# A change to a kernel

A Trainium2 kernel in raw Bass. Each change is traced through the code before it is run; then its result is given, and at the end why.

## The inputs

From the reference program:

~~~python
kernel_name = 'mk_decoder_preln_d1_seqx_r4_8a4c88'
~~~

The reference program's inputs, by name, type and shape:

~~~text
x: float32 [4, 1024, 256]
ctx_1024: float32 [4, 154, 256]
L0_attn_W_in: float32 [256, 1024]
L0_attn_conv_w: float32 [512, 4]
L0_attn_conv_b: float32 [512]
L0_attn_W_x: float32 [512, 32]
L0_attn_W_dt: float32 [512, 512]
L0_attn_b_dt: float32 [512]
L0_attn_A_log: float32 [512, 16]
L0_attn_D: float32 [512]
L0_attn_W_out: float32 [512, 256]
L0_xattn_hW: float32 [256, 256]
L0_xattn_hb: float32 [256]
L0_xattn_cW: float32 [256, 256]
L0_xattn_cb: float32 [256]
L0_xattn_qW: float32 [256, 256]
L0_xattn_qb: float32 [256]
L0_xattn_kW: float32 [256, 256]
L0_xattn_kb: float32 [256]
L0_xattn_vW: float32 [256, 256]
L0_xattn_vb: float32 [256]
L0_xattn_oW: float32 [256, 256]
L0_xattn_ob: float32 [256]
L0_ffn_norm_weight: float32 [256]
L0_ffn_gate_weight: bfloat16 [8, 256]
L0_ffn_gate_bias: bfloat16 [8]
L0_ffn_mlp1_weight: bfloat16 [8, 512, 256]
L0_ffn_mlp1_bias: bfloat16 [8, 512]
L0_ffn_mlp2_weight: bfloat16 [8, 256, 256]
L0_ffn_mlp2_bias: bfloat16 [8, 256]
~~~

## The kernel

This version passes the check below. Parts that the changes do not touch are left out, as marked.

~~~python
from contextlib import ExitStack
import concourse.bass as bass
from concourse import mybir
F32 = mybir.dt.float32
BF16 = mybir.dt.bfloat16
U32 = mybir.dt.uint32
ACT = mybir.ActivationFunctionType
ALU = mybir.AluOpType
AX_X = mybir.AxisListType.X
P = 128
HALF = 512
EPS = 1e-5
LIMIT = 7.0
ALPHA = 1.702
STEP_CAP = 30.0
def decoder_layer(nc, t, out):
    B, S, D = t["x"].shape
    DI = t["W_dt"].shape[0]
    N = t["A_log"].shape[1]
    KTAPS = t["conv_w"].shape[1]
    PAD = KTAPS - 1
    E = t["gate_wT"].shape[1]
    I = t["mlp2_wT"].shape[1]
    LK = t["ctxT"].shape[1] // B
    DK, CT, TT = D // P, DI // P, S // P
    NH = S // HALF
    TH = TT // NH
    KEYS = LK // 2
    ALLK = B * LK
    assert NH == 2 and DK == 2 and I == 2 * P and LK % 2 == 0 and KEYS <= P and E * NH == N
    bd = nc.dram_tensor("b_rows", (B * N, S), F32, kind="Internal").ap()
# ... lines 32 to 38 left out
    with ExitStack() as ctx:
        def sb(name, shape, dt=F32):
            return ctx.enter_context(nc.sbuf_tensor(name, shape, dt))
        def sem(name):
            return ctx.enter_context(nc.semaphore(name))
# ... lines 44 to 46 left out
        w_x = sb("w_x", [P, CT, 2 * N])
        conv_w = sb("conv_w_sb", [P, CT, KTAPS])
        chan = sb("chan", [P, 3, CT])
        a_neg = sb("a_neg", [P, CT * N])
        w1 = sb("w1", [P, E * DK * 2 * I], BF16)
        w2 = sb("w2", [P, E * 2 * D])
        bias1 = sb("bias1", [P, E * 4])
        bias2 = sb("bias2", [64, D])
# ... lines 55 to 59 left out
        w_qo = sb("w_qo", [P, DK, D])
        rows = sb("rows", [64, S])
        ident = sb("ident", [P, P])
        ident16 = sb("ident16", [P, P], BF16)
        ones = bias2[0:1, 0:P]
# ... lines 65 to 70 left out
        xc = sb("xc", [P, CT, S])
        dt = sb("dt", [P, CT, S])
        dtu = sb("dtu", [P, CT, S])
        b_bc = sb("b_bc", [P, NH, HALF])
        c_tok = sb("c_tok", [P, TT, N])
# ... lines 76 to 78 left out
        work = sb("work", [P, 10240])
        wbc = sb("wbc", [P, 2, HALF])
        res = sb("res", [P, TH, D])
# ... lines 82 to 89 left out
        h = work[:, 0:4096].rearrange("p (c d t) -> p c d t", c=2, d=CT)
        dbu = work[:, 4096:6144].rearrange("p (r t) -> p r t", r=4)
        ex_g = work[:, 6144:7168].rearrange("p (j t) -> p j t", j=2)
        ex_t = work[:, 7168:8192].rearrange("p (j t) -> p j t", j=2)
# ... lines 94 to 103 stand in the diff
        nf = work[:, 5120:6144].bitcast(BF16).rearrange("p (a d) -> p a d", a=TT)
        o = [6144]
        def small(*shape):
            n = 1
            for extent in shape:
# ... lines 109 to 113 left out
        lg16 = small(TT, E // 2).bitcast(BF16)
        lg, m8, i8f, comb = (small(TT, E) for _ in range(4))
        i8 = small(TT, 8).bitcast(U32)
        tw = small(4, TT)
        tden = small(1, TT)[:, 0, :]
        eq = small(2, TT, E)
        o = [0]
# ... lines 121 to 127 stand in the diff
        vT = ctxT
        fbias = part(4 * DK).rearrange("p (n k) -> p n k", n=4)
        bq = part(DK).rearrange("p (k n) -> p k n", n=1)
        o_row = part(D)
        ob_row = part(D)[0:1, :]
        a_log = part(CT * N)
# ... lines 134 to 145 stand in the diff
        w_fold = sem("w_fold")
        w_late = sem("w_late")
        passed = sem("passed")
        consts = sem("consts")
        shift_set = sem("shift_set")
        act_scaled = sem("act_scaled")
        dve_scaled = sem("dve_scaled")
        fold_ready = sem("fold_ready")
        fold_kept = sem("fold_kept")
        fold_stored = sem("fold_stored")
# ... lines 156 to 159 left out
        b_stored = sem("b_stored")
# ... lines 161 to 170 left out
        act_freed = sem("act_freed")
        dve_freed = sem("dve_freed")
        conv_done = sem("conv_done")
# ... lines 174 to 179 stand in the diff
        dbu_ready = sem("dbu_ready")
        scan_done = sem("scan_done")
        hT_ready = sem("hT_ready")
# ... lines 183 to 185 left out
        l_ready = sem("l_ready")
        t_ready = sem("t_ready")
        neg_ready = sem("neg_ready")
        lin_ready = sem("lin_ready")
        u_ready = sem("u_ready")
        a_ready = sem("a_ready")
        aw_ready = sem("aw_ready")
        p2_ready = sem("p2_ready")
# ... lines 194 to 207 left out
        halves = range(NH)
        jobs_a = ([("T", k, c) for c in halves for k in range(DK)] +
                  [("X", d, c) for d in range(CT) for c in halves] +
                  [("B", 0, c) for c in halves] + [("C", 0, 0)] +
                  [("S", d, c) for d in range(CT) for c in halves])
        jobs_c = ([("Z", d, c) for d in range(CT) for c in halves] +
                  [("Y", d, c) for d in range(CT) for c in halves] +
                  [("O", a, 0) for a in range(TT)] +
                  [("T2", k, c) for c in halves for k in range(DK)] +
                  [("Q", a, 0) for a in range(TT)] +
                  [("PT", k, c) for c in halves for k in range(2)] +
# ... lines 219 to 224 stand in the diff
        index, freed = {}, {}
        for i, job in enumerate(jobs_a + jobs_c):
            mine = job[0] in by_act
            n_freed[mine] += 1
            index[job], freed[job] = i + 1, (mine, n_freed[mine])
        def wait_apart(eng, sem, value):
            eng.wait_ge(sem, value)
            eng.sem_inc(passed, 1)
        def wait_mm(eng, b, job):
            eng.wait_ge(mm_ready, b * n_jobs + index[job])
        def wait_freed(eng, b, job):
            mine, n = freed[job]
            eng.wait_ge(act_freed if mine else dve_freed, b * n_freed[mine] + n)
        def bank_of(job):
            jobs = jobs_a if job in jobs_a else jobs_c
            return ps[:, jobs.index(job) % 8, :]
        FOLD_LOADS = 6 + 1 + 1 + 4
        fold_jobs = ([("WQH", k, 0) for k in range(DK)] + [("c", k, c) for k in range(DK) for c in range(2)] +
                     [("k", k, c) for k in range(DK) for c in range(2)] +
                     [("v", k, c) for k in range(DK) for c in range(2)] +
                     [("KQ", k, c) for k in range(DK) for c in range(2)] +
                     [("KROW", 0, c) for c in range(2)] + [("WQO", k, 0) for k in range(DK)] +
# ... lines 247 to 252 stand in the diff
        def unit(b, hf, it, par, c):
            return b * units_row + hf * (units_row // 2) + it * 4 + par * 2 + c
        def state(b, hf, it, par):
            return b * N + hf * (N // 2) + it * 2 + par
        ITS = N // 4
        DBU_CREDIT, SCAN_CREDIT, HT_CREDIT, AW_CREDIT, A_CREDIT, P2_CREDIT = 8, 4, 2, 4, 2, 4
# ... lines 259 to 279 left out
        def _(sp):
# ... lines 281 to 305 left out
            sp.dma_start(vod.rearrange("(b p) f -> p b f", p=KEYS),
                         vo_all.rearrange("p (b f) -> p b f", b=B)).then_inc(fold_stored, 16)
            sp.dma_start(k_rowd.rearrange("b (o f) -> o b f", o=1), k_row.rearrange("o (b f) -> o b f", b=B)
                         ).then_inc(fold_stored, 16)
            sp.wait_ge(fold_stored, 3 * 16)
            def phase_a(b):
# ... lines 312 to 315 left out
                sp.dma_start(kq[:, :, :], kqd[bass.ds(b * P, P), :].rearrange("p (k f) -> p k f", k=DK)
                             ).then_inc(kv_loaded, 16)
                sp.dma_start(vo[:, :, :], vod[bass.ds(b * KEYS, KEYS), :].rearrange("p (k f) -> p k f", k=2)
# ... lines 319 to 325 stand in the diff
                    wait_apart(sp, out_stored, (bp * 2 + hf) * 16 + STORE_CREDIT)
                    sp.dma_start(res[:, :, :],
                                 x2d[bass.ds(bp * S + hf * HALF, HALF), :].rearrange("(a p) d -> p a d", p=P)
                                 ).then_inc(res_loaded, 16)
                def store_out(hf):
                    wait_apart(sp, out_ready, bp * 2 + hf + 1)
                    sp.dma_start(out_rows[bass.ds(bp * S + hf * HALF, HALF), :].rearrange("(a p) d -> p a d", p=P),
                                 res[:, :, :]).then_inc(out_stored, 16)
# ... lines 334 to 367 left out
        def _(pool):
# ... lines 369 to 373 left out
            pool.memset(ones, 1.0).then_inc(consts, 1)
            pool.memset(minus_half[:, :], -0.5).then_inc(consts, 1)
            pool.iota(iota[:, 0, :], [[1, E]], base=0, channel_multiplier=0,
                      allow_small_or_imprecise_dtypes=True).then_inc(consts, 1)
            pool.wait_ge(consts, 1)
            pool.affine_select(out=ident[:, :], in_=ident[:, :], compare_op=ALU.not_equal, fill=1.0, base=0,
                               pattern=[[-1, P]], channel_multiplier=1).then_inc(consts, 1)
            pool.wait_ge(consts, 5)
            pool.tensor_copy(ident16[:, :], ident[:, :]).then_inc(consts, 1)
            def norm_scale(n):
                pool.wait_ge(ve_ready, n + 1)
                pool.tensor_tensor(rstd[:, :], ve[:, :], minus_half[:, :], ALU.pow).then_inc(rstd_ready, 1)
# ... lines 386 to 393 stand in the diff
                                           ALU.mult).then_inc(dtu_ready, 1)
            def loop(b, bp):
                def weigh(hf, it, par, c):
                    s = unit(bp, hf, it, par, c)
                    if c == 0:
                        pool.wait_ge(wbc_loaded[1 - par], (bp * 2 * ITS + hf * ITS + it) * 16 + 16 * par)
                    wait_apart(pool, p2_ready, s - 5 + P2_CREDIT)
                    pool.wait_ge(a_ready, s - 1 + A_CREDIT)
                    pool.tensor_tensor(ex_a[:, c, :], ex_l[:, c, :], wbc[:, 1 - par, :],
                                       ALU.mult).then_inc(aw_ready, 1)
                def body(hf, it, par, c, first):
                    if b is not None:
                        pool.wait_ge(b_loaded[c], state(b, hf, it, par) * 16 + 16)
                        pool.wait_ge(dtu_ready, b * CT * NH + CT * NH)
                        for d in range(CT):
                            pool.wait_ge(scan_done, unit(b, hf, it, par, c) * CT + d + 1)
                            pool.tensor_tensor(dbu[:, d, :], dtu[:, d, c * HALF:(c + 1) * HALF],
                                               b_bc[:, c, :], ALU.mult).then_inc(dbu_ready, 1)
# ... lines 412 to 421 left out
            def phase_c(b):
                for d in range(CT):
                    for c in halves:
                        wait_freed(pool, b, ("Y", d, c))
                        cols = slice(c * HALF, (c + 1) * HALF)
# ... lines 427 to 433 left out
        def _(act):
            act.sem_inc(g_ready, 1)
            act.sem_inc(l_ready, 1)
            for dst, name in ((qwT, "qWT"), (cwT, "cWT"), (kwT, "kWT"), (vwT, "vWT"), (owT, "oWT")):
                act.dma_start(dst, t[name].rearrange("(k p) f -> p k f", p=P)).then_inc(w_fold, 16)
            act.dma_start(hwb[:, :, 0:D], t["hW"].rearrange("(k p) f -> p k f", p=P)).then_inc(w_fold, 16)
            act.dma_start(hwb[:, :, D:D + 1], t["hb"].rearrange("(k p o) -> p k o", p=P, o=1),
                          allow_slow_non_contiguous=True).then_inc(w_fold, 16)
            act.dma_start(ctxT, t["ctxT"].rearrange("(k p) f -> p k f", p=P)).then_inc(w_fold, 16)
            for i, name in enumerate(("qb", "cb", "kb", "vb")):
                act.dma_start(fbias[:, i, :], t[name].rearrange("(k p) -> p k", p=P),
                              allow_slow_non_contiguous=True).then_inc(w_fold, 16)
            act.dma_start(ob_row, t["ob"].rearrange("(a f) -> a f", a=1)).then_inc(w_fold, 16)
            act.wait_ge(w_early, 9 * 16)
            act.activation(a_neg[:, :], a_log, ACT.Exp).then_inc(act_scaled, 1)
# ... lines 449 to 478 stand in the diff
                    wait_mm(act, b, job)
                    act.activation(xnT[:, k, c * HALF:(c + 1) * HALF], bank_of(job), ACT.Copy
                                   ).then_inc(act_freed, 1)
                def conv_in(d):
                    for c in halves:
                        wait_mm(act, b, ("X", d, c))
                        act.activation(xp[:, d % 2, PAD + c * HALF:PAD + (c + 1) * HALF],
# ... lines 486 to 507 stand in the diff
                    act.wait_ge(shift_set, 3)
                    act.wait_ge(dve_scaled, 5)
                def body(hf, it, par, c):
                    def decay(d):
                        wait_apart(act, scan_done, unit(b, hf, it, par, c) * CT + d + 3)
                        act.activation(ps[:, d % 2, :], dt[:, d, c * HALF:(c + 1) * HALF], ACT.Exp,
                                       scale=a_neg[:, bass.ds(it * 2 + (d * N + hf * (N // 2) + par), 1)]
                                       ).then_inc(exp_ready, 1)
                    def gate_in():
                        wait_apart(act, a_ready, s - 1 + A_CREDIT)
                        wait_apart(act, p1_ready, s * 2 + 1)
                        act.activation(ex_g[:, c, :], ps[:, 4, :], ACT.Relu, scale=-1.0,
                                       bias=bias1[:, bass.ds(col, 1)]).then_inc(g_ready, 1)
                    def linear_in():
                        wait_apart(act, aw_ready, s - 1 + AW_CREDIT)
                        wait_apart(act, p1_ready, s * 2 + 2)
                        act.activation(ex_l[:, c, :], ps[:, 5, :], ACT.Relu, scale=-1.0,
                                       bias=bias1[:, bass.ds(col + 2, 1)]).then_inc(l_ready, 1)
                    def gate_tanh_():
                        wait_apart(act, g_ready, s + 2)
                        act.activation(ex_t[:, c, :], ex_g[:, c, :], ACT.Tanh, scale=-ALPHA / 2,
                                       bias=shift[:, 1:2]).then_inc(t_ready, 1)
                    def negated():
                        wait_apart(act, t_ready, s + 1)
                        act.activation(ex_g[:, c, :], ex_g[:, c, :], ACT.Identity, bias=shift[:, 0:1]
                                       ).then_inc(neg_ready, 1)
                    def linear():
                        wait_apart(act, l_ready, s + 2)
                        act.activation(ex_l[:, c, :], ex_l[:, c, :], ACT.Relu, scale=-1.0,
                                       bias=shift[:, 2:3]).then_inc(lin_ready, 1)
                    if bp is not None:
# ... lines 539 to 549 stand in the diff
                            for c in halves:
                                body(hf, it, par, c)
            def phase_c(b):
                for i, (_, d, c) in enumerate(jobs_c[0:8]):
# ... lines 554 to 562 left out
                for a in range(TT):
                    act.wait_ge(negm_ready, b * TT + a + 1)
                    act.activation(probs[:, a, :], bank_of(("Q", a, 0))[:, 0:LK], ACT.Exp, scale=float(D) ** -0.5,
                                   bias=negm[:, a:a + 1], accum_out=rsum[:, a:a + 1]).then_inc(act_freed, 1)
# ... lines 567 to 589 left out
        def _(dve):
# ... lines 591 to 603 left out
            def norm(b, n, dst, done):
# ... lines 605 to 612 left out
                dve.tensor_scalar(ve[:, :], mv[:, :, 1], EPS, None, ALU.add).then_inc(ve_ready, 1)
                dve.wait_ge(rstd_ready, b * 4 + n + 1)
                for a in range(TT):
                    dve.tensor_scalar(dst[:, a, 0:D], xt[:, a, :], mv[:, a, 0:1], rstd[:, a:a + 1],
                                      ALU.subtract, ALU.mult).then_inc(done, 1)
            def phase_a(b):
                links[0] = 0
                norm(b, 0, xn, xn_ready)
                if isinstance(b, int):
# ... lines 622 to 642 stand in the diff
                        dve.wait_ge(conv_done, base + k)
                        dve.scalar_tensor_tensor(v, xp[:, d % 2, k:k + S], conv_w[:, d, k:k + 1], v,
# ... lines 645 to 679 stand in the diff
                    ta = (1 - c) * TH + a
                    n = it * 2 + (hf * (N // 2) + par - (1 if c == 0 else 0))
                    dve.wait_ge(hT_ready, u * TH + a + 1)
                    dve.scalar_tensor_tensor(stage[:, ta, :], ps[:, 2 + a % 2, :], c_tok[:, ta, bass.ds(n, 1)],
                                             stage[:, ta, :], ALU.mult, ALU.add).then_inc(hT_used, 1)
                def finalize(hf):
                    dve.wait_ge(p2_ready, unit(bp, hf, ITS - 1, 1, 1) + 1 + P2_CREDIT)
                    dve.tensor_copy(mix[:, 0:HALF], ps[:, 6, :])
                    dve.tensor_copy(mix[:, HALF:2 * HALF], ps[:, 7, :]).then_inc(mix_taken, 1)
                    dve.wait_ge(mix_taken, bp * 2 + hf + 2)
                    flat16 = xc16[:, hf * TH:(hf + 1) * TH, :].rearrange("p a d -> p (a d)")
                    dve.tensor_tensor(mix[:, :], mix[:, :], flat16, ALU.add).then_inc(mix_added, 1)
# ... lines 692 to 694 left out
                    dve.tensor_tensor(flat, mix[:, :], flat, ALU.add).then_inc(out_ready, 1)
                    wait_apart(dve, out_ready, bp * 2 + hf + 1)
                def body(hf, it, par, c, first):
                    if b is not None:
                        u = unit(b, hf, it, par, c)
                    if bp is not None:
                        s = unit(bp, hf, it, par, c)
                    for d in range(CT):
                        if b is not None:
                            dve.wait_ge(exp_ready, u * CT + d + 1)
                            dve.wait_ge(dbu_ready, u * CT + d + 1 + DBU_CREDIT)
                            start = 0.0 if c == 0 else h[:, 0, d, HALF - 1:HALF]
# ... lines 707 to 712 stand in the diff
                        if b is not None and not (hf == 0 and first):
                            accumulate(hf, it, par, c, d)
# ... lines 715 to 723 stand in the diff
                    for a in range(TH):
                        accumulate(1, ITS, 0, 0, a)
                if bp is not None:
                    finalize(1)
            def phase_c(b):
                for job in jobs_c[0:8]:
                    _, d, c = job
                    cols = slice(c * HALF, (c + 1) * HALF)
                    dve.wait_ge(gate_tanh, b * CT * NH + d * NH + c + 1)
                    dve.scalar_tensor_tensor(dt[:, d, cols], dt[:, d, cols], 1.0, bank_of(job),
                                             ALU.add, ALU.mult).then_inc(dve_freed, 1)
                for job in jobs_c[8:16]:
                    _, d, c = job
                    cols = slice(c * HALF, (c + 1) * HALF)
# ... lines 738 to 792 left out
                for n in range(2):
                    ins = dve.tensor_tensor(eq[:, n, :, :], eq[:, n, :, :],
                                            tw[:, 2 + n, :].rearrange("p (a o) -> p a o", o=1).broadcast_to([P, TT, E]),
                                            ALU.mult)
                link(b, ins)
                dve.tensor_tensor(comb[:, :, :], eq[:, 0, :, :], eq[:, 1, :, :], ALU.add).then_inc(comb_ready, 1)
                if isinstance(b, int):
                    per_row[0] = links[0]
            over_rows(dve, phase_a, loop, phase_c)
# ... lines 802 to 833 stand in the diff
                return mm
            def free_bank(b, jobs, job):
                i = jobs.index(job)
                if i >= 8:
                    wait_freed(pe, b, jobs[i - 8])
            def transposes(b, job, src, idn, n_norm):
                _, k, c = job
                bank = bank_of(job)
                for a in range(TH):
                    mm = pe.transpose(bank[:, a * P:(a + 1) * P], src[:, c * TH + a, k * P:(k + 1) * P], idn[:, :])
                return mm
            def phase_a(b):
                if not isinstance(b, int):
# ... lines 847 to 853 stand in the diff
                        transposes(b, ("T", k, c), xn, ident, 0).then_inc(mm_ready, 1)
                if isinstance(b, int):
                    pe.wait_ge(w_early, 9 * 16)
                for d in range(CT):
                    for c in halves:
                        job = ("X", d, c)
                        free_bank(b, jobs_a, job)
# ... lines 861 to 877 stand in the diff
                        job = ("S", d, c)
                        free_bank(b, jobs_a, job)
                        product(bank_of(job), [(w_dt[:, k, d * P:(d + 1) * P], xc[:, k, c * HALF:(c + 1) * HALF])
                                               for k in range(CT)]).then_inc(mm_ready, 1)
                wait_freed(pe, b, ("B", 0, NH - 1))
                wait_freed(pe, b, ("S", CT - 1, NH - 1))
            def loop(b, bp):
                if bp is not None:
                    wait_freed(pe, bp, ("CT", 0, NH - 1))
                    pe.wait_ge(dve_scaled, 5)
                def transpose_states(u, c, tiles):
                    for a in tiles:
                        pe.wait_ge(hT_used, u * TH + a + 1)
                        for d in range(CT):
                            mm = pe.transpose(ps[:, 2 + a % 2, d * P:(d + 1) * P],
# ... lines 893 to 900 left out
                def down_product(s, c, col):
                    pe.wait_ge(aw_ready, s + 1 + AW_CREDIT)
                    for a in range(TH):
                        mm = pe.matmul(ps[:, 6 + a // 2, (a % 2) * D:(a % 2 + 1) * D],
                                       ex_a[:, c, a * P:(a + 1) * P], w2[:, bass.ds(col, D)],
                                       start=False, stop=True, skip_group_check=True)
                    mm.then_inc(p2_ready, 1)
                def body(hf, it, par, c, first):
                    if bp is not None:
                        s = unit(bp, hf, it, par, c)
                        wcol = (it * 2 + par) * (DK * 2 * I) + c * P
                        for g, taken in ((0, g_ready), (1, l_ready)):
                            pe.wait_ge(taken, s + 1)
                            for k in range(DK):
                                mm = pe.matmul(ps[:, 4 + g, :], w1[:, bass.ds(wcol + (k * 2 * I + g * I), P)],
                                               nfT[:, k, hf * HALF:(hf + 1) * HALF],
                                               start=(k == 0), stop=(k == DK - 1))
                            mm.then_inc(p1_ready, 1)
# ... lines 919 to 931 stand in the diff
                        transpose_states(u, c, range(2))
                windows(pe, body)
# ... lines 934 to 940 stand in the diff
                    pe.wait_ge(mix_taken, b * 2 + 1)
                for job in jobs_c[0:8]:
                    _, d, c = job
                    product(bank_of(job), [(w_in[:, k, DI + d * P:DI + (d + 1) * P], xnT[:, k, c * HALF:(c + 1) * HALF])
                                           for k in range(DK)]).then_inc(mm_ready, 1)
                for job in jobs_c[8:16]:
                    _, d, c = job
                    free_bank(b, jobs_c, job)
                    for a in range(TH):
                        mm = pe.transpose(bank_of(job)[:, a * P:(a + 1) * P],
# ... lines 951 to 966 left out
                for a in range(TT):
# ... lines 968 to 971 left out
                    dst = bank_of(job)[:, 0:LK]
# ... lines 973 to 1030 left out
    E, I2, D = v[ffn + "mlp1_weight"].shape
# ... lines 1032 to 1054 left out
~~~

## The check

Each version is built for the chip and then run in the instruction-level simulator with its race detector on. The run must end, and the outputs must be finite and agree with the reference within bounds. A version can fail by a data race, a semaphore race, a deadlock, NaN or inf, wrong values, a read of memory that it has not written, or a refusal by the build. The simulator fills memory that was never written with NaN and refuses most reads of bytes that still belong to an earlier tile.

## Change 1, to the kernel above

~~~diff
--- before.py
+++ after.py
@@ -94,10 +94,10 @@
         ex_l = work[:, 8192:9216].rearrange("p (j t) -> p j t", j=2)
         ex_a = work[:, 9216:10240].rearrange("p (j t) -> p j t", j=2)
         xp = dtu[:, :, :].rearrange("p a s -> p (a s)")[:, 0:2 * (PAD + S)].rearrange("p (r s) -> p r s", r=2)
-        conv = work[:, 0:2048].rearrange("p (r t) -> p r t", r=2)
-        tanh = work[:, 2048:4096].rearrange("p (r t) -> p r t", r=2)
-        soft = work[:, 4096:5120].rearrange("p (r t) -> p r t", r=2)
-        b_sb = work[0:N, 5120:6144]
+        soft = work[:, 0:CT * NH * HALF].rearrange("p (r t) -> p r t", r=CT * NH)
+        bc_sb = work[0:2 * N, 4096:4096 + S]
+        TANH_AT = 8192
+        tanh = work[:, TANH_AT:TANH_AT + 2 * S].rearrange("p (r t) -> p r t", r=2)
         probs = work[:, 0:TT * LK].rearrange("p (a k) -> p a k", a=TT)
         probsT = work[:, 2048:4096].rearrange("p (k t) -> p k t", k=2)
         square = work[:, 4096:5120].bitcast(BF16).rearrange("p (a d) -> p a d", a=TT)
@@ -121,7 +121,9 @@
         def part(n):
             o[0] += n
             return work[:, o[0] - n:o[0]]
-        qwT, cwT, kwT, vwT, owT = (part(DK * D).rearrange("p (k f) -> p k f", k=DK) for _ in range(5))
+        qwT, cwT = (res[:, i * 2:i * 2 + 2, :] for i in range(2))
+        kwT, vwT = (b_bc[:, i, :].rearrange("p (k f) -> p k f", k=DK) for i in range(2))
+        owT = part(DK * D).rearrange("p (k f) -> p k f", k=DK)
         hwb = part(DK * (D + 1)).rearrange("p (k f) -> p k f", k=DK)
         wqh = part(DK * D).rearrange("p (k f) -> p k f", k=DK)
         ctxT, cT, kT = (part(DK * ALLK).rearrange("p (k f) -> p k f", k=DK) for _ in range(3))
@@ -134,12 +136,12 @@
         xc_flat = xc[:, :, :].rearrange("p a s -> p (a s)")
         stats = xc_flat[:, S:S + 6 * TT].rearrange("p (a n) -> p a n", n=6)
         mv = xc_flat[:, S + 6 * TT:S + 8 * TT].rearrange("p (a n) -> p a n", n=2)
-        bias1_raw = xc_flat[:, 0:E * 2].bitcast(BF16)
-        bias2_raw = xc_flat[:, P:P + D // 2].bitcast(BF16)
+        bias1_raw = wbc[:, 0, 0:E * 2].bitcast(BF16)
+        bias2_raw = wbc[:, 1, 0:D // 2].bitcast(BF16)
         kq_all = part(DK * ALLK).rearrange("p (b k f) -> p b k f", b=B, k=DK)
         k_row = part(ALLK)[0:1, :]
         vo_all = dt[:, :, :].rearrange("p a s -> p (a s)")[0:KEYS, E * D:E * D + 2 * B * D]
-        assert o[0] <= 10240
+        assert o[0] <= TANH_AT
         w2_raw = dt[:, :, :].rearrange("p a d -> p (a d)")[:, 0:E * D].bitcast(BF16)
         ps = ctx.enter_context(nc.psum_tensor("ps", [P, 8, HALF], F32))
         w_early = sem("w_early")
@@ -174,6 +176,7 @@
         tanh_done = sem("tanh_done")
         xc_ready = sem("xc_ready")
         cap_ready = sem("cap_ready")
+        soft_exp = sem("soft_exp")
         soft_ready = sem("soft_ready")
         dtu_ready = sem("dtu_ready")
         exp_ready = sem("exp_ready")
@@ -219,6 +222,8 @@
                   [("V", a, 0) for a in range(TT)] +
                   [("N", k, c) for c in halves for k in range(DK)] + [("G", 0, 0)] +
                   [("CT", 0, c) for c in halves])
+        jobs_s = jobs_a[-CT * NH:]
+        BATCH = CT * NH - 2
         by_act = ("T", "X", "B", "T2", "Q", "PT", "N", "CT")
         n_jobs = len(jobs_a) + len(jobs_c)
         n_freed = {True: 0, False: 0}
@@ -247,6 +252,7 @@
                      [("OROW", 0, 0)] + [("VO", i, 0) for i in range(2 * B)])
         KCH = ALLK // 2
         assert KCH <= HALF
+        FOLD_BANK = 4 + CT * NH
         def fold_at(job):
             return fold_jobs.index(job) + 1
         units_row = N * NH
@@ -319,7 +325,7 @@
                              ).then_inc(kv_loaded, 16)
                 sp.dma_start(rows[0:1, 0:LK], k_rowd[bass.ds(b, 1), :]).then_inc(kv_loaded, 16)
                 wait_freed(sp, b, ("B", 0, NH - 1))
-                sp.dma_start(bd[bass.ds(b * N, N), :], b_sb).then_inc(b_stored, 16)
+                sp.dma_start(bd[bass.ds(b * N, N), :], bc_sb[0:N, :]).then_inc(b_stored, 16)
                 wait_apart(sp, b_stored, b * 16 + 16)
             def loop(b, bp):
                 def load_res(hf):
@@ -386,8 +392,7 @@
             def phase_a(b):
                 norm_scale(b * 4)
                 pool.memset(xp[:, :, 0:PAD], 0.0).then_inc(pad_ready, 1)
-                for d in range(CT):
-                    for c in halves:
+                for _, d, c in jobs_s[0:BATCH]:
                         wait_freed(pool, b, ("S", d, c))
                         cols = slice(c * HALF, (c + 1) * HALF)
                         pool.tensor_tensor(dtu[:, d, cols], dt[:, d, cols], xc[:, d, cols],
@@ -449,30 +454,32 @@
             act.wait_ge(act_scaled, 1)
             act.activation(a_neg[:, :], a_neg[:, :], ACT.Copy, scale=-1.0).then_inc(act_scaled, 1)
             act.activation(w_out[:, :, :], w_out[:, :, :], ACT.Copy, scale=0.5).then_inc(act_scaled, 1)
-            act.wait_ge(w_fold, (FOLD_LOADS + 1) * 16)
-            for i, (what, k, c) in enumerate(fold_jobs):
-                bank = ps[:, i % 8, :]
-                keys = slice(c * KCH, (c + 1) * KCH)
-                act.wait_ge(fold_ready, i + 1)
-                if what == "WQH":
-                    act.activation(wqh[:, k, :], bank[:, 0:D], ACT.Copy)
-                    last = act.activation(bq[:, k, :], bank[:, D:D + 1], ACT.Identity, bias=fbias[:, 0, k:k + 1])
-                elif what in "ckv":
-                    dst = {"c": cT, "k": kT, "v": vT}[what]
-                    last = act.activation(dst[:, k, keys], bank[:, 0:KCH], ACT.Identity,
-                                          bias=fbias[:, 1 + "ckv".index(what), k:k + 1])
-                elif what == "KQ":
-                    last = act.activation(kq_all[:, c * (B // 2):(c + 1) * (B // 2), k, :],
-                                          bank[:, 0:KCH].rearrange("p (b f) -> p b f", b=B // 2), ACT.Copy)
-                elif what == "KROW":
-                    last = act.activation(k_row[:, keys], bank[0:1, 0:KCH], ACT.Copy)
-                elif what == "WQO":
-                    last = act.activation(w_qo[:, k, :], bank[:, 0:D], ACT.Copy)
-                elif what == "OROW":
-                    last = act.activation(o_row[0:1, :], bank[0:1, 0:D], ACT.Copy)
-                else:
-                    last = act.activation(vo_all[:, k * D:(k + 1) * D], bank[0:KEYS, 0:D], ACT.Copy)
-                last.then_inc(fold_kept, 1)
+            def keep_folded(first, last_one):
+                act.wait_ge(w_fold, (FOLD_LOADS + 1) * 16)
+                for i in range(first, min(last_one, len(fold_jobs))):
+                    what, k, c = fold_jobs[i]
+                    bank = ps[:, (FOLD_BANK + i) % 8, :]
+                    keys = slice(c * KCH, (c + 1) * KCH)
+                    act.wait_ge(fold_ready, i + 1)
+                    if what == "WQH":
+                        act.activation(wqh[:, k, :], bank[:, 0:D], ACT.Copy)
+                        last = act.activation(bq[:, k, :], bank[:, D:D + 1], ACT.Identity, bias=fbias[:, 0, k:k + 1])
+                    elif what in "ckv":
+                        dst = {"c": cT, "k": kT, "v": vT}[what]
+                        last = act.activation(dst[:, k, keys], bank[:, 0:KCH], ACT.Identity,
+                                              bias=fbias[:, 1 + "ckv".index(what), k:k + 1])
+                    elif what == "KQ":
+                        last = act.activation(kq_all[:, c * (B // 2):(c + 1) * (B // 2), k, :],
+                                              bank[:, 0:KCH].rearrange("p (b f) -> p b f", b=B // 2), ACT.Copy)
+                    elif what == "KROW":
+                        last = act.activation(k_row[:, keys], bank[0:1, 0:KCH], ACT.Copy)
+                    elif what == "WQO":
+                        last = act.activation(w_qo[:, k, :], bank[:, 0:D], ACT.Copy)
+                    elif what == "OROW":
+                        last = act.activation(o_row[0:1, :], bank[0:1, 0:D], ACT.Copy)
+                    else:
+                        last = act.activation(vo_all[:, k * D:(k + 1) * D], bank[0:KEYS, 0:D], ACT.Copy)
+                    last.then_inc(fold_kept, 1)
             def phase_a(b):
                 for job in jobs_a[0:4]:
                     _, k, c = job
@@ -486,22 +493,28 @@
                                        bank_of(("X", d, c)), ACT.Copy).then_inc(act_freed, 1)
                 def silu_tanh(d):
                     act.wait_ge(conv_done, b * CT * KTAPS + (d + 1) * KTAPS)
-                    act.activation(tanh[:, d % 2, :], conv[:, d % 2, :], ACT.Tanh).then_inc(tanh_done, 1)
+                    act.activation(tanh[:, d % 2, :], xc[:, d, :], ACT.Tanh).then_inc(tanh_done, 1)
                 conv_in(0)
                 conv_in(1)
                 for d in range(CT):
                     silu_tanh(d)
                     if d + 2 < CT:
                         conv_in(d + 2)
+                    if isinstance(b, int) and d:
+                        keep_folded((d - 1) * 8, d * 8 if d < CT - 1 else len(fold_jobs))
+                if isinstance(b, int):
+                    act.wait_ge(fold_stored, 3 * 16)
                 for c in halves:
                     wait_mm(act, b, ("B", 0, c))
-                    act.activation(b_sb[:, c * HALF:(c + 1) * HALF], bank_of(("B", 0, c))[0:N, :], ACT.Copy
+                    act.activation(bc_sb[:, c * HALF:(c + 1) * HALF], bank_of(("B", 0, c))[0:2 * N, :], ACT.Copy
                                    ).then_inc(act_freed, 1)
-                for i in range(CT * NH):
-                    act.wait_ge(cap_ready, b * CT * NH + i + 1)
-                    act.activation(soft[:, i % 2, :], soft[:, i % 2, :], ACT.Exp).then_inc(soft_ready, 1)
-                    act.wait_ge(soft_ready, b * 2 * CT * NH + 2 * i + 1)
-                    act.activation(soft[:, i % 2, :], soft[:, i % 2, :], ACT.Ln, bias=1.0).then_inc(soft_ready, 1)
+                for batch in (range(BATCH), range(BATCH, CT * NH)):
+                    for i in batch:
+                        act.wait_ge(cap_ready, b * CT * NH + i + 1)
+                        act.activation(soft[:, i, :], soft[:, i, :], ACT.Exp).then_inc(soft_exp, 1)
+                    for i in batch:
+                        act.wait_ge(soft_exp, b * CT * NH + i + 1)
+                        act.activation(soft[:, i, :], soft[:, i, :], ACT.Ln, bias=1.0).then_inc(soft_ready, 1)
                 wait_freed(act, b, ("S", CT - 1, NH - 1))
             def loop(b, bp):
                 if bp is not None:
@@ -539,11 +552,19 @@
                         s = unit(bp, hf, it, par, c)
                         col = it * 8 + (par * 4 + c)
                     expert = (gate_in, linear_in, gate_tanh_, negated, linear) if bp is not None else ()
-                    for i in range(max(CT, len(expert))):
-                        if b is not None and i < CT:
-                            decay(i)
-                        if i < len(expert):
-                            expert[i]()
+                    if b is not None:
+                        decay(0)
+                        decay(1)
+                    for step in expert[0:2]:
+                        step()
+                    if b is not None:
+                        decay(2)
+                    for step in expert[2:3]:
+                        step()
+                    if b is not None:
+                        decay(3)
+                        for step in expert[3:5]:
+                            step()
                 for hf in range(2):
                     with act.Fori(0, ITS) as it:
                         for par in range(2):
@@ -622,21 +643,12 @@
                     dve.wait_ge(w_early, 9 * 16)
                     dve.tensor_scalar(conv_w[:, :, :], conv_w[:, :, :], 0.5, None, ALU.mult).then_inc(dve_scaled, 1)
                     dve.tensor_scalar(chan[:, 0, :], chan[:, 0, :], 0.5, None, ALU.mult).then_inc(dve_scaled, 1)
-                    dve.wait_ge(w_late, 7 * 16)
-                    dve.tensor_scalar(w2[:, :], w2_raw, -0.5, None, ALU.mult).then_inc(dve_scaled, 1)
-                    dve.tensor_copy(bias2[32:32 + E, :], bias2_raw[32:32 + E, :]).then_inc(dve_scaled, 1)
-                    dve.tensor_scalar(bias1[:, :], bias1_raw[:, :], -1.0, LIMIT, ALU.mult, ALU.add
-                                      ).then_inc(dve_scaled, 1)
-                    dve.wait_ge(dve_scaled, 5)
-                    dve.wait_ge(consts, 6)
-                    dve.wait_ge(fold_stored, 3 * 16)
+                    dve.wait_ge(dve_scaled, 2)
                 def convolve(d):
                     wait_freed(dve, b, ("X", d, NH - 1))
                     if d == 0:
                         dve.wait_ge(pad_ready, b + 1)
-                    if d >= 2:
-                        dve.wait_ge(xc_ready, b * CT + d - 1)
-                    v, base = conv[:, d % 2, :], b * CT * KTAPS + d * KTAPS
+                    v, base = xc[:, d, :], b * CT * KTAPS + d * KTAPS
                     dve.tensor_scalar(v, xp[:, d % 2, 0:S], conv_w[:, d, 0:1], chan[:, 0, d:d + 1],
                                       ALU.mult, ALU.add).then_inc(conv_done, 1)
                     for k in range(1, KTAPS):
@@ -645,35 +657,48 @@
                                                  ALU.mult, ALU.add).then_inc(conv_done, 1)
                 def silu(d):
                     dve.wait_ge(tanh_done, b * CT + d + 1)
-                    dve.scalar_tensor_tensor(xc[:, d, :], tanh[:, d % 2, :], 1.0, conv[:, d % 2, :],
+                    dve.scalar_tensor_tensor(xc[:, d, :], tanh[:, d % 2, :], 1.0, xc[:, d, :],
                                              ALU.add, ALU.mult).then_inc(xc_ready, 1)
                 convolve(0)
                 for d in range(CT):
                     if d + 1 < CT:
                         convolve(d + 1)
                     silu(d)
+                if isinstance(b, int):
+                    dve.wait_ge(w_late, 7 * 16)
+                    dve.tensor_scalar(w2[:, :], w2_raw, -0.5, None, ALU.mult).then_inc(dve_scaled, 1)
+                    dve.tensor_copy(bias2[32:32 + E, :], bias2_raw[32:32 + E, :]).then_inc(dve_scaled, 1)
+                    dve.tensor_scalar(bias1[:, :], bias1_raw[:, :], -1.0, LIMIT, ALU.mult, ALU.add
+                                      ).then_inc(dve_scaled, 1)
+                    dve.wait_ge(dve_scaled, 5)
+                    dve.wait_ge(fold_stored, 3 * 16)
                 wait_mm(dve, b, ("C", 0, 0))
-                dve.tensor_copy(c_tok[:, :, :].rearrange("p a n -> p (a n)"),
-                                bank_of(("C", 0, 0))[:, 0:TT * N]).then_inc(dve_freed, 1)
+                dve.tensor_copy(c_tok[:, :, :],
+                                bank_of(("C", 0, 0)).rearrange("p (a n) -> p a n", n=2 * N)[:, 0:TT, N:2 * N]
+                                ).then_inc(dve_freed, 1)
                 dve.memset(stage[:, :, :], 0.0)
                 def cap(i):
                     job = ("S", i // NH, i % NH)
                     wait_mm(dve, b, job)
-                    if i >= 2:
-                        wait_freed(dve, b, ("S", (i - 2) // NH, i % NH))
-                    dve.tensor_scalar(soft[:, i % 2, :], bank_of(job), chan[:, 1, i // NH:i // NH + 1], STEP_CAP,
+                    dve.tensor_scalar(soft[:, i, :], bank_of(job), chan[:, 1, i // NH:i // NH + 1], STEP_CAP,
                                       ALU.add, ALU.min).then_inc(cap_ready, 1)
                 def step(i):
                     d, c = i // NH, i % NH
-                    dve.wait_ge(soft_ready, b * 2 * CT * NH + 2 * i + 2)
+                    dve.wait_ge(soft_ready, b * CT * NH + i + 1)
                     dve.scalar_tensor_tensor(dt[:, d, c * HALF:(c + 1) * HALF], bank_of(("S", d, c)),
-                                             chan[:, 1, d:d + 1], soft[:, i % 2, :],
+                                             chan[:, 1, d:d + 1], soft[:, i, :],
                                              ALU.add, ALU.max).then_inc(dve_freed, 1)
-                cap(0)
+                for i in range(BATCH):
+                    cap(i)
                 for i in range(CT * NH):
-                    if i + 1 < CT * NH:
-                        cap(i + 1)
+                    if BATCH <= i + 2 < CT * NH:
+                        cap(i + 2)
                     step(i)
+                for i in range(BATCH, CT * NH):
+                    d, c = i // NH, i % NH
+                    wait_freed(dve, b, ("S", d, c))
+                    dve.tensor_tensor(dtu[:, d, c * HALF:(c + 1) * HALF], dt[:, d, c * HALF:(c + 1) * HALF],
+                                      xc[:, d, c * HALF:(c + 1) * HALF], ALU.mult).then_inc(dtu_ready, 1)
             def loop(b, bp):
                 def accumulate(hf, it, par, c, a):
                     u = unit(b, hf, it, par, c) - 1
@@ -707,6 +732,13 @@
                             dve.tensor_tensor_scan(h[:, c, d, :], ps[:, d % 2, :], dbu[:, d, :], start,
                                                    ALU.mult, ALU.add).then_inc(scan_done, 1)
                         if bp is not None and d == CT - 1:
+                            if b is None:
+                                wait_apart(dve, t_ready, s + 1)
+                                dve.tensor_scalar(ex_g[:, c, :], ex_g[:, c, :], LIMIT, None, ALU.subtract
+                                                  ).then_inc(neg_ready, 1)
+                                dve.wait_ge(l_ready, s + 2)
+                                dve.tensor_scalar(ex_l[:, c, :], ex_l[:, c, :], 2 * LIMIT, -1.0, ALU.min, ALU.mult
+                                                  ).then_inc(lin_ready, 1)
                             wait_apart(dve, neg_ready, s + 1)
                             dve.scalar_tensor_tensor(ex_t[:, c, :], ex_t[:, c, :], 1.0, ex_g[:, c, :],
                                                      ALU.add, ALU.mult).then_inc(u_ready, 1)
@@ -715,9 +747,10 @@
                     if bp is not None:
                         wait_apart(dve, lin_ready, s + 1)
                         dve.wait_ge(u_ready, s + 1)
-                        dve.scalar_tensor_tensor(ex_l[:, c, :], ex_l[:, c, :], 1.0 - LIMIT, ex_t[:, c, :],
+                        dve.scalar_tensor_tensor(ex_l[:, c, :], ex_l[:, c, :],
+                                                 1.0 - LIMIT if b is not None else 1.0 + LIMIT, ex_t[:, c, :],
                                                  ALU.add, ALU.mult).then_inc(a_ready, 1)
-                        if hf == 1 and first:
+                        if hf == 1 and isinstance(it, int) and par * NH + c == (0 if b is not None else 1):
                             finalize(0)
                 windows(dve, body)
                 if b is not None:
@@ -802,32 +835,35 @@
         @block.tensor
         def _(pe):
             pe.sem_inc(p2_ready, P2_CREDIT)
-            pe.wait_ge(w_fold, (FOLD_LOADS + 1) * 16)
-            pe.wait_ge(consts, 6)
-            for i, (what, k, c) in enumerate(fold_jobs):
-                bank = ps[:, i % 8, :]
-                cols = slice(k * P, (k + 1) * P)
-                keys = slice(c * KCH, (c + 1) * KCH)
-                need = {"WQH": 0, "c": 0, "k": fold_at(("c", 1, 1)), "v": fold_at(("k", 1, 1)),
-                        "KQ": fold_at(("k", 1, 1)), "KROW": fold_at(("k", 1, 1)), "WQO": fold_at(("WQH", 1, 0)),
-                        "OROW": fold_at(("WQH", 1, 0)), "VO": fold_at(("OROW", 0, 0))}[what]
-                need = max(need, i - 7)
-                if need:
-                    pe.wait_ge(fold_kept, need)
-                pairs = {"WQH": lambda: [(qwT[:, q, cols], hwb[:, q, :]) for q in range(DK)],
-                         "c": lambda: [(cwT[:, q, cols], ctxT[:, q, keys]) for q in range(DK)],
-                         "k": lambda: [(kwT[:, q, cols], cT[:, q, keys]) for q in range(DK)],
-                         "v": lambda: [(vwT[:, q, cols], cT[:, q, keys]) for q in range(DK)],
-                         "KQ": lambda: [(wqh[:, q, cols], kT[:, q, keys]) for q in range(DK)],
-                         "KROW": lambda: [(bq[:, q, :], kT[:, q, keys]) for q in range(DK)],
-                         "WQO": lambda: [(wqh[:, q, cols], owT[:, q, :]) for q in range(DK)],
-                         "OROW": lambda: [(bq[:, q, :], owT[:, q, :]) for q in range(DK)] + [(ones[0:1, 0:1], ob_row)],
-                         "VO": lambda: [(vT[:, q, k * KEYS:(k + 1) * KEYS], owT[:, q, :]) for q in range(DK)]
-                               + [(ones[0:1, 0:KEYS], o_row[0:1, :])]}[what]()
-                for n, (left, right) in enumerate(pairs):
-                    dst = bank[0:left.shape[1], 0:right.shape[1]]
-                    mm = pe.matmul(dst, left, right, start=(n == 0), stop=(n == len(pairs) - 1))
-                mm.then_inc(fold_ready, 1)
+            def fold():
+                pe.wait_ge(w_fold, (FOLD_LOADS + 1) * 16)
+                pe.wait_ge(consts, 6)
+                for i, (what, k, c) in enumerate(fold_jobs):
+                    bank = ps[:, (FOLD_BANK + i) % 8, :]
+                    cols = slice(k * P, (k + 1) * P)
+                    keys = slice(c * KCH, (c + 1) * KCH)
+                    need = {"WQH": 0, "c": 0, "k": fold_at(("c", 1, 1)), "v": fold_at(("k", 1, 1)),
+                            "KQ": fold_at(("k", 1, 1)), "KROW": fold_at(("k", 1, 1)), "WQO": fold_at(("WQH", 1, 0)),
+                            "OROW": fold_at(("WQH", 1, 0)), "VO": fold_at(("OROW", 0, 0))}[what]
+                    need = max(need, i - 7)
+                    if i < 8:
+                        wait_freed(pe, 0, jobs_a[FOLD_BANK + i - 8])
+                    if need:
+                        pe.wait_ge(fold_kept, need)
+                    pairs = {"WQH": lambda: [(qwT[:, q, cols], hwb[:, q, :]) for q in range(DK)],
+                             "c": lambda: [(cwT[:, q, cols], ctxT[:, q, keys]) for q in range(DK)],
+                             "k": lambda: [(kwT[:, q, cols], cT[:, q, keys]) for q in range(DK)],
+                             "v": lambda: [(vwT[:, q, cols], cT[:, q, keys]) for q in range(DK)],
+                             "KQ": lambda: [(wqh[:, q, cols], kT[:, q, keys]) for q in range(DK)],
+                             "KROW": lambda: [(bq[:, q, :], kT[:, q, keys]) for q in range(DK)],
+                             "WQO": lambda: [(wqh[:, q, cols], owT[:, q, :]) for q in range(DK)],
+                             "OROW": lambda: [(bq[:, q, :], owT[:, q, :]) for q in range(DK)] + [(ones[0:1, 0:1], ob_row)],
+                             "VO": lambda: [(vT[:, q, k * KEYS:(k + 1) * KEYS], owT[:, q, :]) for q in range(DK)]
+                                   + [(ones[0:1, 0:KEYS], o_row[0:1, :])]}[what]()
+                    for n, (left, right) in enumerate(pairs):
+                        dst = bank[0:left.shape[1], 0:right.shape[1]]
+                        mm = pe.matmul(dst, left, right, start=(n == 0), stop=(n == len(pairs) - 1))
+                    mm.then_inc(fold_ready, 1)
             def product(bank, pairs):
                 for n, (left, right) in enumerate(pairs):
                     mm = pe.matmul(bank, left, right, start=(n == 0), stop=(n == len(pairs) - 1))
@@ -847,7 +883,7 @@
                     wait_freed(pe, b - 1, ("CT", 0, NH - 1))
                     wait_freed(pe, b - 1, ("G", 0, 0))
                 else:
-                    pe.wait_ge(fold_kept, len(fold_jobs))
+                    pe.wait_ge(consts, 6)
                 for c in halves:
                     pe.wait_ge(xn_ready, b * 2 * TT + (c + 1) * TH)
                     for k in range(DK):
@@ -861,17 +897,22 @@
                         wait_freed(pe, b, ("T", DK - 1, c))
                         product(bank_of(job), [(w_in[:, k, d * P:(d + 1) * P], xnT[:, k, c * HALF:(c + 1) * HALF])
                                                for k in range(DK)]).then_inc(mm_ready, 1)
+                if isinstance(b, int):
+                    fold()
+                    pe.wait_ge(fold_kept, len(fold_jobs))
                 pe.wait_ge(xc_ready, b * CT + CT)
                 for c in halves:
                     job = ("B", 0, c)
                     free_bank(b, jobs_a, job)
-                    product(bank_of(job)[0:N, :], [(w_x[:, d, 0:N], xc[:, d, c * HALF:(c + 1) * HALF])
+                    product(bank_of(job)[0:2 * N, :], [(w_x[:, d, :], xc[:, d, c * HALF:(c + 1) * HALF])
                                                    for d in range(CT)]).then_inc(mm_ready, 1)
                 job = ("C", 0, 0)
                 free_bank(b, jobs_a, job)
-                for a in range(TT):
-                    mm = product(bank_of(job)[:, a * N:(a + 1) * N],
-                                 [(xc[:, d, a * P:(a + 1) * P], w_x[:, d, N:2 * N]) for d in range(CT)])
+                wait_freed(pe, b, ("B", 0, NH - 1))
+                pe.sem_inc(passed, 1)
+                for a in range(TT):
+                    mm = pe.transpose(bank_of(job)[:, a * 2 * N:(a + 1) * 2 * N], bc_sb[:, a * P:(a + 1) * P],
+                                      ident[0:2 * N, 0:2 * N])
                 mm.then_inc(mm_ready, 1)
                 for d in range(CT):
                     for c in halves:
@@ -919,13 +960,14 @@
                     if b is not None and not (hf == 0 and first):
                         transpose_states(unit(b, hf, it, par, c) - 1, 1 - c, range(2, TH))
                     if bp is not None:
-                        if isinstance(it, int) and par == 0 and c == 1:
+                        lag = 1 if b is not None else 2
+                        place = par * NH + c - lag
+                        if isinstance(it, int) and place == 0:
                             bias_product(hf)
-                        if not first:
-                            down_product(s - 1, 1 - c, (it * 2 + par) * (2 * D) + (c - 1) * D
-                                         if c == 0 else (it * 2 + par) * (2 * D))
+                        if not isinstance(it, int) or place >= 0:
+                            down_product(s - lag, (c - lag) % NH, it * (4 * D) + place * D)
                         elif hf == 1:
-                            down_product(s - 1, 1 - c, (2 * E - 1) * D)
+                            down_product(s - lag, (c - lag) % NH, (2 * E + place) * D)
                     if b is not None:
                         u = unit(b, hf, it, par, c)
                         pe.wait_ge(scan_done, u * CT + CT + SCAN_CREDIT)
@@ -934,7 +976,8 @@
                 if b is not None:
                     transpose_states(unit(b, 1, ITS - 1, 1, 1), 1, range(2, TH))
                 if bp is not None:
-                    down_product(unit(bp, 1, ITS - 1, 1, 1), 1, (2 * E - 1) * D)
+                    for c in range(1 if b is not None else 0, NH):
+                        down_product(unit(bp, 1, ITS - 1, 1, c), c, (2 * E - NH + c) * D)
             def phase_c(b):
                 pe.wait_ge(hT_used, unit(b, 1, ITS - 1, 1, 1) * TH + TH + HT_CREDIT)
                 if not isinstance(b, int):
~~~

### Trace

1. The diff in order.
   - Work map: `conv` goes; `soft` becomes 8 slots at 0:4096, `bc_sb` 32 rows at 4096:5120, `tanh` 8192:10240.
   - `qwT, cwT` move to `res`, `kwT, vwT` to `b_bc`, and the raw biases to `wbc`; the assert becomes `TANH_AT`.
   - New semaphore `soft_exp`; `BATCH`, `FOLD_BANK`; the bd store takes `bc_sb[0:N]`.
   - Pool makes six `dtu` tiles; DVE makes two.
   - ACT: `keep_folded` moves into phase_a; batched Exp/Ln; new decay/expert order, with the last two expert steps on DVE when `b is None`.
   - DVE: the convolution runs in `xc`; late weight scaling; cap/step batching; `finalize(0)` placement.
   - PE: `fold()` after the X jobs; B has 32 rows; C comes by transpose; `down_product` gets a `lag` of 1 or 2.

2. Sizes. `jobs_c[0:8]` is Z, so CT*NH = 8 and CT = 4; DK = 2 gives D = 256. The c_tok and HALF lines fit S = 1024 and TT = 8. `soft` has 8*512 = 4096 columns. `qwT` needs 2*256 per half of `res` [4, 256], and `kwT` 512 per slot of `b_bc`. Both fit. The five former parts held 2560 columns; four left (2048), and the limit fell by 2048, so the assert keeps exactly its old slack.

3. Fold banks. FOLD_BANK = 12, so fold job 0 uses bank 4 and waits for `jobs_a[4]`, X(0,0), also bank 4; job 7 uses bank 3 and waits for `jobs_a[11]`, bank 3. Later jobs wait `fold_kept` i-7. ACT drains 0:8 after conv_in(3), then 8:16, then 16:31. silu_tanh(2) needs convolve(2), which needs only X frees and silu(0). No cycle appears here. PE waits for all 31 before B. Where the sync queue loads x lies in left-out lines.

4. In-place convolution. Does the removed `xc_ready` wait expose `tanh[:, 0]` to silu_tanh(2) while silu(0) reads? ACT waits `conv_done` for convolve(2), issued after silu(0) on DVE, which the Trainium skill's PSUM page calls a strict FIFO queue. The kernel itself relies on a later increment covering an earlier copy, as with the two `mix` copies. The statistics in `xc` at d = 1 are read before `xn_ready`, which X(1) needs. Closed.

5. B and C. `bank[0:32]` goes to `bc_sb[0:32]`. PE waits B freed before transposing [32,128] against `ident[0:32, 0:32]` into 32 columns per a; 8*32 = 256 columns fit one bank. DVE takes columns 16:32 of each group. ACT waits `fold_stored` 48 before overwriting the fold area. The operands are legal and written.

6. Softplus. DVE caps 0..5, then step(4) is preceded by cap(6) and step(5) by cap(7). ACT's first batch needs caps 0..5 only; steps 0..3 need only its Ln results. The second batch needs caps 6 and 7, already issued. S banks 7,0..6 need X, B and C frees, not steps. `dtu_ready` gets six from Pool and two from DVE, and its wait is the full 8b+8, so no subset meets it.

7. Tail arithmetic on DVE. With `ex_l` = relu(7 - l), the old chain ends with max(14 - ex, 0) - 6; the new one with 8 - min(ex, 14): equal. `t_ready`, `l_ready` and `neg_ready` values continue by unit. Earlier ACT increments of `neg_ready` precede the `t_ready` that DVE waits for. That change closes.

8. Down-product indices at lag 2. Places are -2, -1, 0, 1. At hf = 1 the peeled trip uses columns (2E-2)*D and (2E-1)*D, and `finalize(0)` follows the second unit, matching the two outstanding products. The final loop covers c = 0 and 1. Values and columns agree.

9. What protects `ex_a[:, c, :]` under lag 2? Pool's `weigh` is unchanged. It uses `wbc[:, 1 - par, :]` and waits `a_ready` for `s - 1 + A_CREDIT`, so label s processes unit s-2. It writes the slot that unit s-4 used, as c alternates between two slots. The write must therefore follow `down_product(s-4)`.

10. The explicit wait is `p2_ready, s - 5 + P2_CREDIT`. PE starts the semaphore at 4 and each `down_product` adds one; `finalize` confirms this with unit + 1 + 4. So the wait proves only s-5 products, units up to s-6. At s = 10 it wants 9, five products, units 0..4; the slot's last reader is unit 6.

11. Is there another order? With lag 1, PE body 7 issues p1(7), then down(6); body 8 issues p1(8). Unit 8's result needs p1(8), and the Trainium skill states that MATMULs start and complete in program order. Hence `a_ready` for unit 8 implies down(6) finished. The old transitive edge closes it.

12. With lag 2, body 7 issues p1(7), then down(5); body 8 issues p1(8) and only afterwards down(6). Path: `p1_ready` for 8, then ACT gate_in, linear_in, tanh, then DVE and `a_ready` for 8, then Pool's write of unit 8 into `ex_a[:, 0]`. down(6), reading `ex_a[:, 0]`, follows p1(8) on PE, so nothing on this path waits for it. linear_in's `aw_ready` concerns Pool's writes, not PE's reads. The `wbc_loaded` wait concerns a load; its issuing lines are left out, but it guards `wbc`. No printed line orders the two accesses. The ACT and DVE work between makes the overlap unlikely in time, but supplies no edge.

13. Remaining checks: decay still keeps its scan credit per d; with b present, lag is 1 and step 11 holds. `res`, `b_bc` and `wbc` are reused only in later loops, after `fold_stored` and scaling.

14. Weighing: phase_a changes and arithmetic close. The outstanding fault is the last loop's unordered read of `ex_a` by PE against Pool's overwrite two units later. The forecast is a data race, with some doubt from the left-out Pool and sync lines.

Verdict before the run: it fails with a data race (chance of passing: 36 in 100).

### Result

The version failed with a data race.

~~~text
RaceCondition: Single-core race (core 0)
WRITE(work) without proper synchronization with prior op READ(work) which is PE instruction #4080, but this WRITE is only synchronized with PE instructions through #4075.
Prior Instruction I-9325 :  PE Matmult wait:S[aw_ready]>=101 out=[dt.float32@ps_set+3072:[[4096, 128], [1, 256]]] in=[dt.float32@w2_set:[[4096, 128], [1, 256]], dt.float32@work_set+9216:[[10240, 128], [1, 128]]] start_tensor_calc=False stop_tensor_calc=True tile_size=(128, 128) tile_position=(0, 0) 
Current Instruction I-1700 :  PL TensorTensor wait:S[a_ready]>=R[Pool_tmp_1697] out=[dt.float32@work_set+9216:[[10240, 128], [1, 512]]] in=[dt.float32@work_set+8192:[[10240, 128], [1, 512]], dt.float32@wbc_set+512:[[1024, 128], [1, 512]]] op=AluOpType.mult  update:S[aw_ready]++1
~~~

## Trying a fix

Steps 9 to 12 found it: PE #4080 waits `aw_ready` 101, unit 96's `down_product` reading `ex_a[:, 0]` (`work`+9216); Pool's I-1700 overwrites that slot, proven only through #4075. `weigh` must count `s - 3` products, through unit `s - 4`; its own `p2_ready` line is the place.

~~~diff
--- before.py
+++ after.py
@@ -403,5 +403,5 @@
                     if c == 0:
                         pool.wait_ge(wbc_loaded[1 - par], (bp * 2 * ITS + hf * ITS + it) * 16 + 16 * par)
-                    wait_apart(pool, p2_ready, s - 5 + P2_CREDIT)
+                    wait_apart(pool, p2_ready, s - 3 + P2_CREDIT)
                     pool.wait_ge(a_ready, s - 1 + A_CREDIT)
                     pool.tensor_tensor(ex_a[:, c, :], ex_l[:, c, :], wbc[:, 1 - par, :],
~~~

The wait now covers the product of unit s-4, the last reader of the slot, for either lag. A stricter wait risks deadlock, but that product needs only `weigh` label s-2, and PE issues it in body s-2 at the latest. At unit 16 of a half boundary `finalize(0)` needs earlier labels only. The remaining doubt is another race in the last loop that this one hid, or the left-out Pool peel. Chance of passing: 83 in 100.

The patched version passed the check.

The patched version passed, so the race is gone and no deadlock or second race shows; it was not run on a chip. The patch cures the fault: the wait now counts the slot's last reader. No part of the change is given up, and where `lag` is 1 the matmul order already gave this edge. The forecast's doubt over the left-out Pool peel did not come true. Its sentence that `finalize(0)` needs earlier labels only is not right: `finalize(0)` waits for unit 15's product, which needs `weigh` label 17. By the new count that label asks only for products through unit 13, so its wait closes no cycle. No other printed place needs mending.

## Why change 1 failed

The rule, from the code and the message: an overwrite of a reused slot must be ordered after the slot's last reader, for example by a wait that counts it or by a chain through other engines.

Before the change `wait_apart(pool, p2_ready, s - 5 + P2_CREDIT)` was already too low by itself. PE issued each `down_product` ahead of the matmuls two units later, and that queue order, reached through `a_ready`, protected the slot. With `lag` at 2 the `down_product` of unit s-4 is issued after the matmuls of unit s-2, so the `a_ready` of unit s-2 no longer implies it.

On a chip the pair is unordered too, but ACT, DVE and Pool work precedes the write; whether it ever lands early is not run.

The trace in hindsight. The forecast of the trace was right, by the right cause. Steps 9 to 12 decided it, and they hold. Steps 10 to 12 use units 6 to 10 as stand-ins; the real pair is unit 96 and likely unit 98, with the same arithmetic. Step 7 rests on unprinted `shift` values, and step 9 partly on the `a_ready` credit, which is raised in left-out lines. Step 12's doubt about left-out lines is settled: the simulator finds no such order. The patched version touches only this wait and passes, so the rest of the change passes the check as written.

To carry over. When a change delays a reader on one engine's queue, recount every wait that guards its buffer's reuse: an order that came only through that queue's issue order can vanish while the explicit wait is unchanged.
